# A change to a kernel

A Trainium2 kernel in Tile. Each change is traced through the code before it is run; then its result is given, and at the end why.

## The kernel

This version passes the check below. Parts that the changes do not touch are left out, as marked.

~~~python
import struct
from contextlib import ExitStack
import concourse.bass as bass
import concourse.tile as tile
from concourse import mybir
from concourse.bass import ds
from concourse.masks import make_identity
from concourse._compat import with_exitstack
F32 = mybir.dt.float32
BF16 = mybir.dt.bfloat16
I32 = mybir.dt.int32
U16 = mybir.dt.uint16
# ... lines 13 to 20 left out
P = 128
# ... lines 22 to 25 left out
def common_path(
# ... lines 27 to 35 left out
    b1: bass.AP,
# ... lines 37 to 42 left out
):
    nc = tc.nc
    N, C = x.shape
    E = src.shape[0]
    HC = W.shape[1]
    D = a.shape[0] // 2
    H = HC // D
    HID = W1.shape[1]
    NX = Wg.shape[1]
    KC = C // P
    KH = HID // P
    EPS = 1e-5
    SLOPE = 0.2
    NB = -(-N // P)
# ... lines 57 to 60 left out
    ND, NC, WIN = 14, 4, 40
    NR = WIN - ND
    NS = NC * P
    T = ND + NC
    HT = T // 3
    TW = HC + 2 * H
    FB = 4
    NPH = -(-NB // FB)
    G = P // 4
    RW = C + 4
# ... lines 71 to 75 left out
    const = ctx.enter_context(tc.tile_pool(name="const", bufs=1))
    dram = ctx.enter_context(tc.tile_pool(name="scratch", bufs=1, space=DRAM))
    dram4 = ctx.enter_context(tc.tile_pool(name="scratch4", bufs=4, space=DRAM))
    table = dram.tile([N, TW], F32, name="table")
    keys = dram.tile([NWIN, WIN], I32, name="keys")
# ... lines 81 to 93 left out
    before = const.tile([P, P], F32, name="before")
    nc.vector.tensor_scalar(before, iota_r, iota_p, None, op0=ALU.is_gt)
    ones = const.tile([P, P], F32, name="ones")
    nc.vector.memset(ones, 1.0)
    token = const.tile([P, NB], F32, name="token")
    nc.gpsimd.iota(token, pattern=[[P, NB]], base=0, channel_multiplier=1,
# ... lines 100 to 102 left out
    bd3 = const.tile([3, NX * C], BF16, name="bd3")
# ... lines 104 to 106 left out
    first_f = const.tile([P, NB + 1], F32, name="first_f")
    nc.gpsimd.iota(first_f[:, 0:1], pattern=[[0, 1]], base=0, channel_multiplier=KS,
                   allow_small_or_imprecise_dtypes=True)
    first = const.tile([P, NB + 1], I32, name="first")
    nc.gpsimd.iota(first[:, 0:1], pattern=[[0, 1]], base=0, channel_multiplier=KS)
    cnt = const.tile([P, NB], F32, name="cnt")
    late = const.tile([P, NB, 2], F32, name="late")
    bad = const.tile([P, 3], F32, name="bad")
    src_term = const.tile([P, NB, 2 * H, 3], BF16, name="src_term")
    def rows_of(b):
        return min(P, N - b * P)
    def rsqrt(pool, o, var, name):
        n = list(var.shape)
        ve = pool.tile(n, F32, name=name + "ve")
        nc.vector.tensor_scalar(ve, var, EPS, None, op0=ALU.add)
        gi = pool.tile(n, I32, name=name + "gi")
        nc.vector.tensor_single_scalar(gi, ve.bitcast(I32), 1, op=ALU.logical_shift_right)
        nc.vector.tensor_scalar(gi, gi, -1.0, float(0x5F375A00), op0=ALU.mult, op1=ALU.add)
        g = gi.bitcast(F32)
        sq = pool.tile(n, F32, name=name + "sq")
        for it in range(3):
            nc.vector.tensor_mul(sq, g, g)
            nc.vector.scalar_tensor_tensor(sq, sq, -0.5, ve, op0=ALU.mult, op1=ALU.mult)
            nc.vector.scalar_tensor_tensor(o if it == 2 else g, sq, 1.5, g, op0=ALU.add, op1=ALU.mult)
    def thirds(o, v, pool, name):
        piece = pool.tile([3, v.shape[-1]], BF16, name=name, bufs=1)
        for i in range(3):
            nc.vector.tensor_copy(piece, v)
            if i == 0:
                nc.vector.tensor_scalar(o, piece, ident[:3, 0:1], None, op0=ALU.mult)
            else:
                nc.vector.scalar_tensor_tensor(o, piece, ident[:3, i:i + 1], o, op0=ALU.mult, op1=ALU.add)
            if i < 2:
                nc.vector.tensor_sub(v, v, piece)
    with ExitStack() as edges:
        edges.enter_context(tc.manual_schedule())
        plan = []
        def at(slot, place, fn, *args):
            plan.append((slot, place, len(plan), fn, args))
        kp = edges.enter_context(tc.tile_pool(name="keyp", bufs=2))
        gp = edges.enter_context(tc.tile_pool(name="gath", bufs=6))
        ep = edges.enter_context(tc.tile_pool(name="edge", bufs=2))
        fc = edges.enter_context(tc.tile_pool(name="ffnc", bufs=1))
        fw = edges.enter_context(tc.tile_pool(name="ffnw", bufs=2))
        pfix = edges.enter_context(tc.tile_pool(name="pfix", bufs=1, space=PSUM))
        ps2 = edges.enter_context(tc.tile_pool(name="eps2", bufs=2, space=PSUM))
        pff = edges.enter_context(tc.tile_pool(name="pff", bufs=3, space=PSUM))
        fix = pfix.tile([P, 512], F32, name="fix")
        iota_ps = fix[:, :P]
        nc.vector.tensor_copy(iota_ps, iota_r)
# ... lines 157 to 166 stand in the diff
            nc.sync.dma_start(out=t[:, :E0], in_=v[:E0 * P].rearrange("(p c) -> p c", c=E0))
            return t
        src_i = load_edges("src_i", src, 0x1FFF)
        dst_i = load_edges("dst_i", dst, 0)
        if E > E0 * P:
            with nc.allow_non_contiguous_dma(reason="under 128 edges"):
                for t, v in ((src_i, src), (dst_i, dst)):
                    nc.sync.dma_start(out=t[:E - E0 * P, E0:E0 + 1],
                                      in_=v[E0 * P:].rearrange("(p c) -> p c", c=1))
        w_sb = sp.tile([P, KC, TW], F32, name="w_sb")
        nc.scalar.dma_start(out=w_sb[:, :, :HC], in_=W.rearrange("(k p) c -> p k c", p=P))
        a_bc = sp.tile([P, 2 * D], F32, name="a_bc")
        nc.scalar.dma_start(out=a_bc, in_=a.partition_broadcast(P))
        bias = sp.tile([P, TW], F32, name="bias")
        nc.scalar.dma_start(out=bias[:, :HC], in_=Wb.partition_broadcast(P))
        key0 = src_i
        keya = sp.tile([P, ES], F32, name="keya")
        keyb = sp.tile([P, ES], F32, name="keyb")
        flat = keys.rearrange("n w -> (n w)")
        filler = sp.tile([P, KS - ES], I32, name="filler")
        nc.gpsimd.memset(filler, 0x43FFE000)
        junk1 = sp.tile([P, H], F32, name="junk1")
# ... lines 189 to 192 left out
        def exchange(v, o, d, flip):
# ... lines 194 to 196 left out
            if n:
# ... lines 198 to 200 left out
                pairs.append((a4[:, :, 0, :], hi[0], b4[:, :, 0, :], hi[1]))
            r = ES - n
            if r > d:
# ... lines 204 to 207 left out
                pairs.append((v[:, lo0:lo1], hi[0], o[:, lo0:lo1], hi[1]))
# ... lines 209 to 214 left out
            for c0, c1 in stays:
                if c1 > c0:
                    nc.vector.tensor_copy(o[:, c0:c1], v[:, c0:c1])
        steps = []
        half = 1
        while half < ES:
            d, flip = half, True
            while d:
                steps.append((d, flip))
                d, flip = d // 2, False
            half *= 2
        bufs = [key0.bitcast(F32)] + [keyb if i % 2 == 0 else keya for i in range(len(steps))]
# ... lines 227 to 229 left out
        def keep_keys():
            nc.sync.dma_start(out=by_row[:, :ES], in_=bufs[-1].bitcast(I32))
        bias3 = sp.tile([3, TW], BF16, name="bias3")
        sq = sp.tile([P, KC, H], F32, name="sq")
        top = sp.tile([P, H], F32, name="top")
        junk2 = sp.tile([P, D], F32, name="junk2")
        def columns(k):
            v = bias if k == KC else w_sb[:, k, :]
            for h in range(H):
                for j, av in ((HC + h, a_bc[:, D:]), (HC + H + h, a_bc[:, :D])):
                    nc.vector.scalar_tensor_tensor(junk2, v[:, h * D:(h + 1) * D], 1.0, av,
                                                   op0=ALU.mult, op1=ALU.mult, accum_out=v[:, j:j + 1])
        def bound():
            nc.vector.tensor_mul(sq, w_sb[:, :, HC:HC + H], w_sb[:, :, HC:HC + H])
            p_sq = ps2.tile([P, 512], F32, name="pm")
            for k in range(KC):
                nc.tensor.matmul(p_sq[:, :H], ones, sq[:, k, :], start=(k == 0), stop=(k == KC - 1))
            nc.scalar.activation(top, p_sq[:, :H], AF.Sqrt, scale=1.001 * C)
        def bias_rows():
            nc.vector.tensor_add(bias[:, HC + H:], bias[:, HC + H:], bias[:, HC:HC + H])
            nc.vector.tensor_add(bias[:, HC + H:], bias[:, HC + H:], top)
            nc.vector.tensor_scalar(bias[:, HC:HC + H], top, -1.0, None, op0=ALU.mult)
# ... lines 252 to 304 stand in the diff
            for k in range(KC):
                nc.tensor.transpose(pT[:, k * P:(k + 1) * P], xn[:, k * P:(k + 1) * P], ident)
        def n_turned(b):
            xT = node["xT", b] = wp.tile([P, KC * P], F32, name="xT")
            nc.scalar.copy(xT, node.pop(("pT", b))[:, :KC * P])
        def n_project(b):
            pW = node["pW", b] = pff.tile([P, 512], F32, name="pf")
            xT = node.pop(("xT", b))
            nc.tensor.matmul(pW[:, :TW], ones_bf[:3, :], bias3, start=True, stop=False)
            for k in range(KC):
# ... lines 315 to 336 stand in the diff
            nc.vector.tensor_scalar(fac[:, :, 0, :], z_all, 1.0 - SLOPE, 0.0, op0=ALU.mult, op1=ALU.min)
            nc.vector.tensor_scalar(fac[:, :, 1, :], z_all, SLOPE - 1.0, 0.0, op0=ALU.mult, op1=ALU.min)
            nc.scalar.activation(facf, facf, AF.Exp)
        def node_terms():
            for i in range(3):
                nc.vector.tensor_copy(src_term[:, :, :, i], facf)
                if i < 2:
                    nc.vector.tensor_sub(facf, facf, src_term[:, :, :, i])
        for k in range(KC):
            early(0.1, columns, k)
        early(0.2, bound)
        early(0.3, columns, KC)
# ... lines 349 to 381 stand in the diff
            pre.close()
            wts = edges.enter_context(tc.tile_pool(name="wts", bufs=1))
            wt["w1"] = wts.tile([P, KC, HID], F32, name="w1_sb")
            nc.sync.dma_start(out=wt["w1"], in_=W1.rearrange("(k p) f -> p k f", p=P))
            wt["b1"] = wts.tile([P, KH], F32, name="b1_sb")
            wt["wg"] = wts.tile([P, KH, G], F32, name="wg_sb")
            nc.vector.memset(wt["wg"], 0.0)
            with nc.allow_non_contiguous_dma(reason="small loads"):
                nc.sync.dma_start(out=wt["b1"], in_=b1.rearrange("(j p) -> p j", p=P))
                nc.sync.dma_start(out=wt["wg"][:, :, :NX], in_=Wg.rearrange("(j p) e -> p j e", p=P))
            wt["bg"] = wts.tile([P, NX], F32, name="bg_bc")
            nc.sync.dma_start(out=wt["bg"], in_=bg.partition_broadcast(P))
            wt["wd"] = wts.tile([P, NX * KH * C], F32, name="wd_sb")
# ... lines 395 to 398 left out
        def expert_weights(e):
            wdv = wt["wd"].rearrange("p (e j c) -> p e j c", e=NX, c=C)
            nc.sync.dma_start(out=wdv[:, e], in_=Wd[e].rearrange("(j p) c -> p j c", p=P))
        def expert_bias():
            v = fw.tile([P, KH, 2 * P], F32, name="hT").rearrange("p j t -> p (j t)")[:3, :NX * C]
# ... lines 404 to 411 left out
        win, kept, rows, own, sums, res = {}, {}, {}, {}, {}, {}
        def window(b):
            win[b] = kp.tile([P, WIN], I32, name="win")
            seen["latest"] = "win"
            nc.gpsimd.indirect_dma_start(
                out=win[b], out_offset=None, in_=keys[:, :],
                in_offset=bass.IndirectOffsetOnAxis(ap=first[:, b:b + 1], axis=1))
        def measure(b):
            w = win[b].bitcast(F32)
            mine = kp.tile([P, WIN], F32, name="mine")
            mark = int(0x40000000 + ((b + 1) << 20))
            nc.vector.tensor_scalar(mine, w, of_bits(mark), None, op0=ALU.is_lt, op1=ALU.add,
                                    accum_out=cnt[:, b:b + 1])
            nc.vector.tensor_add(first_f[:, b + 1:b + 2], first_f[:, b:b + 1], cnt[:, b:b + 1])
# ... lines 426 to 432 stand in the diff
            nc.tensor.matmul(p_o[:, 1:2], ones, kept[b]["over"], start=True, stop=True)
        def split(b):
            w = win.pop(b)
            over, p_o = kept[b]["over"], kept[b]["po"]
            nc.vector.tensor_copy(late[:, b, :], p_o)
            base = late[:, b, 0:1]
            stop = kp.tile([P, 1], F32, name="stop")
            nc.vector.tensor_add(stop, base, over)
            rest_i = kp.tile([P, NR], I32, name="rest_i")
            nc.vector.tensor_single_scalar(rest_i, w[:, ND:], 0xFFFFF, op=ALU.bitwise_and)
            rest = kp.tile([P, NR + 1], F32, name="rest")
            nc.vector.tensor_scalar(rest[:, :NR], rest_i, 8192.0, None, op0=ALU.add)
            nc.vector.tensor_copy(rest[:, NR:], base)
            pick = kp.tile([P, NS], F32, name="pick")
            nc.vector.tensor_scalar(pick, iota_s, base, None, op0=ALU.is_ge)
            nc.vector.scalar_tensor_tensor(pick, iota_s, stop, pick, op0=ALU.is_lt, op1=ALU.mult)
            top_i = kp.tile([P, ND], I32, name="top_i")
# ... lines 450 to 458 stand in the diff
            nc.vector.tensor_scalar(cnt, late[:, :, 1], float(NS), None, op0=ALU.is_gt, op1=ALU.max,
                                    accum_out=bad[:, 1:2])
            p_bad = fix[:1, 488:491]
            nc.tensor.matmul(p_bad, ones[:, :1], bad, start=True, stop=True)
            odd_f = fc.tile([1, 1], F32, name="odd_f")
            nc.vector.tensor_reduce(odd_f, p_bad, AX.X, ALU.max)
            nc.vector.tensor_scalar(odd, odd_f, 0.0, None, op0=ALU.is_gt)
        def gather_late(b):
            k = kept[b]
            k["pm"] = ps2.tile([P, 512], F32, name="pm")
            pk = k["pm"][:, :NC * (NR + 1)].rearrange("p (c r) -> p c r", c=NC)
            for c in range(NC):
                nc.tensor.matmul(pk[:, c, :], k["pick"][:, c * P:(c + 1) * P], k["rest"], start=True, stop=True)
        def choose(b):
            k = kept[b]
            loc, dsti = k["loc"], k["dsti"]
            pk = k["pm"][:, :NC * (NR + 1)].rearrange("p (c r) -> p c r", c=NC)
            col = kp.tile([P, NC], F32, name="col")
            nc.vector.tensor_sub(col, slot_of, pk[:, :, NR])
            hit = kp.tile([P, NC, NR], F32, name="hit")
# ... lines 479 to 481 left out
            got = kp.tile([P, NC], F32, name="got")
            nc.vector.tensor_reduce(got, hit, AX.X, ALU.add)
            got_i = kp.tile([P, NC], I32, name="got_i")
            nc.vector.tensor_copy(got_i, got)
            nc.vector.tensor_single_scalar(dsti[:, ND:], got_i, 0x1FFF, op=ALU.bitwise_and)
            nc.vector.tensor_single_scalar(got_i, got_i, 13, op=ALU.logical_shift_right)
            nc.vector.tensor_scalar(loc[:, ND:], got_i, -1.0, None, op0=ALU.add)
        def spread(b):
            k = kept[b]
            pl = k.pop("pm")[:T, 512 - P:]
            nc.tensor.transpose(pl, k["loc"], ident)
            lT = kp.tile([T, P], BF16, name="lT")
            nc.scalar.copy(lT, pl)
            lrow = dram4.tile([T, P], BF16, name="lrow")
            nc.sync.dma_start(out=lrow, in_=lT)
            k["lbc"] = kp.tile([P, T * P], BF16, name="lbc")
            nc.sync.dma_start(out=k["lbc"], in_=lrow.rearrange("t p -> (t p)").partition_broadcast(P))
        def compare(b):
            lbc = kept[b]["lbc"]
            nc.vector.tensor_scalar(lbc, lbc, iota_p, None, op0=ALU.is_equal)
        def factors(b):
            k = kept[b]
            k["ps"] = ps2.tile([P, 512], F32, name="pm")
            p_s = k["ps"][:, :T * 2 * H * 3].rearrange("p (t c) -> p t c", t=T)
            lbc = k.pop("lbc")
            for t in range(T):
                nc.tensor.matmul(p_s[:, t], lbc[:, t * P:(t + 1) * P],
                                 src_term[:, b].rearrange("p a i -> p (a i)"), start=True, stop=True)
        def factor_sums(b):
            k = kept[b]
            k["fs"] = ep.tile([P, T, 2 * H], F32, name="fs")
            p_s = k.pop("ps")[:, :T * 2 * H * 3].rearrange("p (t a i) -> p t a i", t=T, i=3)
            nc.vector.tensor_reduce(k["fs"], p_s, AX.X, ALU.add)
        def fetch(b, q):
            wg = gp.tile([P, HT, TW], F32, name="wg")
            seen["latest"] = "wg"
            for t in range(HT):
                nc.gpsimd.indirect_dma_start(
                    out=wg[:, t, :], out_offset=None, in_=table[:, :],
                    in_offset=bass.IndirectOffsetOnAxis(ap=kept[b]["dsti"][:, q * HT + t:q * HT + t + 1], axis=0))
            rows[b, q] = [wg]
        def owned(b):
            r = rows_of(b)
            own[b] = ep.tile([P, 2, C], F32, name="own")
            nc.sync.dma_start(out=own[b][:r, 0, :], in_=x[b * P:b * P + r, :])
            nc.sync.dma_start(out=own[b][:r, 1, :], in_=table[b * P:b * P + r, :HC])
        def compare_back(b, q):
            hot = ep.tile([P, HT, P], F32, name="hot", bufs=3)
            nc.vector.tensor_tensor(hot, iota_ps.unsqueeze(1).to_broadcast([P, HT, P]),
                                    kept[b]["loc"][:, q * HT:(q + 1) * HT].unsqueeze(2).to_broadcast([P, HT, P]),
                                    op=ALU.is_equal)
            rows[b, q].append(hot)
        def weigh(b, q):
            wg = rows[b, q][0]
            ts = slice(q * HT, (q + 1) * HT)
            w0 = P + (b % 2) * T * H
            p_w = fix[:, w0:w0 + T * H].rearrange("p (t h) -> p t h", h=H)[:, ts, :]
            fe = ep.tile([P, HT, 2 * H], F32, name="fe")
            nc.vector.tensor_mul(fe, kept[b]["fs"][:, ts, :], wg[:, :, HC:])
            nc.vector.tensor_max(p_w, fe[:, :, :H], fe[:, :, H:])
            nc.scalar.copy(wg[:, :, HC:HC + H], p_w)
            wgv = wg[:, :, :HC].rearrange("p t (h d) -> p t h d", d=D)
            nc.vector.tensor_mul(wgv, wgv, p_w.unsqueeze(3).to_broadcast([P, HT, H, D]))
        def add_up(b, q):
            wg, hot = rows.pop((b, q))
            if q == 0:
                sums[b] = ps2.tile([P, HC + H], F32, name="p_a")
            for t in range(HT):
                nc.tensor.matmul(sums[b], hot[:, t, :], wg[:, t, :HC + H],
                                 start=(q == 0 and t == 0), stop=(q * HT + t == T - 1))
        def finish(b):
            kept.pop(b)
            r = rows_of(b)
# ... lines 555 to 562 left out
            xo, wo = own[b][:r, 0, :], own.pop(b)[:r, 1, :]
            p_a = sums.pop(b)
            lone = ep.tile([P, 1], F32, name="lone")
            nc.vector.tensor_scalar(lone[:r], p_a[:r, HC:HC + 1], 0.0, None, op0=ALU.is_equal)
            den = ep.tile([P, H], F32, name="den")
            nc.vector.tensor_scalar(den[:r], p_a[:r, HC:], lone[:r], None, op0=ALU.add)
            nc.vector.reciprocal(den[:r], den[:r])
            nc.vector.scalar_tensor_tensor(xo, wo, lone[:r], xo, op0=ALU.mult, op1=ALU.add)
            for h in range(H):
                hs = slice(h * D, (h + 1) * D)
                nc.vector.scalar_tensor_tensor(o[:, hs], p_a[:r, hs], den[:r, h:h + 1], xo[:, hs],
                                               op0=ALU.mult, op1=ALU.add)
            st = ep.tile([P, 6], F32, name="st2")
            nc.vector.bn_stats(st[:r], o[:, :C])
            nc.vector.bn_aggr(res[k]["mom"][:r, i, :], st[:r])
# ... lines 578 to 586 left out
        nc.vector.tensor_scalar(done, heads[:1], 1.0 / P, None, op0=ALU.mult)
        seen = {}
        idle = fc.tile([1, 1], F32, name="idle")
        def distinct(ins, group):
            if group in seen:
                tc.declare_no_dep(ins, group=group, reason="places are distinct")
            tc.add_to_no_dep_group(group, ins)
            seen[group] = 1
        def apart(group):
            if seen.get("latest") == group:
                nc.gpsimd.memset(idle, 0.0)
            seen["latest"] = group
        def normed(v, name):
            xn = fw.tile([P, C], F32, name=name)
            nc.scalar.activation(xn, v[:, :C], AF.Identity, bias=v[:, C:C + 1], scale=v[:, C + 1:C + 2])
# ... lines 602 to 680 left out
        def g_choose(k):
            bs = blocks_of(k)
            nb = len(bs)
            lg, mx = res[k].pop("lg")[:, :nb], res[k].pop("mx")[:, :nb]
            mxb = mx.unsqueeze(2).to_broadcast([P, nb, NX])
            sx = fw.tile([P, FB], F32, name="sx")[:, :nb]
            nc.vector.tensor_reduce(sx, lg, AX.X, ALU.add)
# ... lines 688 to 690 left out
            nc.vector.tensor_copy(res[k]["rows"][:, :nb, C + 2], mx)
# ... lines 692 to 696 left out
            r = rows_of(bs[-1])
            if r < P:
                nc.vector.memset(oh, 0.0)
            for b0, b1, rr in ((0, nb - 1, P), (nb - 1, nb, r)) if r < P else ((0, nb, P),):
                if b1 > b0:
                    nc.vector.tensor_tensor(oh[:rr, b0:b1], ordb[:rr, b0:b1], mxb[:rr, b0:b1], op=ALU.is_equal)
# ... lines 703 to 708 left out
        def g_place(k):
            nb = len(blocks_of(k))
            oh, pr = res[k].pop("oh"), res[k].pop("pr")
            p_bef = pr[:, :nb * NX].rearrange("p (b e) -> p b e", e=NX)
            p_tot = pr[:, 64:64 + nb * NX].rearrange("p (b e) -> p b e", e=NX)
            at = fw.tile([P, FB + 1, NX], F32, name="at")
# ... lines 715 to 721 left out
            nc.vector.tensor_reduce(place[:, :nb], at[:, :nb], AX.X, ALU.add)
            place_i = res[k]["place"] = fw.tile([P, FB], I32, name="place_i")
            nc.vector.tensor_copy(place_i[:, :nb], place[:, :nb])
        def g_send(k):
            place_i, rr = res[k].pop("place"), res[k].pop("rows")
            for i, b in enumerate(blocks_of(k)):
                r = rows_of(b)
                apart("rows")
                st = nc.gpsimd.indirect_dma_start(
                    out=by_expert[:, :], out_offset=bass.IndirectOffsetOnAxis(ap=place_i[:r, i:i + 1], axis=0),
                    in_=rr[:r, i, :], in_offset=None)
                distinct(st.ins, "rows")
        def pad_lists():
            end_i = fw.tile([1, NX], I32, name="end_i")
            nc.vector.tensor_copy(end_i, count[:1])
            for e in range(NX):
                _, eo = nc.values_load_multi_w_load_instructions(
                    end_i[:, e:e + 1], engines=[SP], min_val=0, max_val=SPARE - P,
                    skip_runtime_bounds_check_because="a list holds N rows at most")
                st = nc.sync.dma_start(out=by_expert[ds(eo[0], P), :], in_=blank)
                distinct(st.ins, "rows")
        def tabulate(k, n, last):
            if last:
                pad_lists()
            full_i = fw.tile([1, NX], I32, name="full_i")
            nc.vector.tensor_scalar(full_i, count[:1], float(P - 1 if last else 0), None, op0=ALU.add)
# ... lines 748 to 753 left out
            nc.vector.tensor_tensor_scan(upto[:, 1:], avail, avail, 0.0, op0=ALU.add, op1=ALU.max)
# ... lines 755 to 762 left out
            nc.vector.tensor_reduce(tab_f[:, 0, :], past[:, :, 1:], AX.X, ALU.add)
# ... lines 764 to 766 left out
            nc.vector.tensor_reduce(tab_f[:, 1, :], pickd, AX.X, ALU.add)
            nc.vector.tensor_add(tab_f[:, 1, :], tab_f[:, 1, :], iota_s[:1, :n])
            if last:
                spare = fw.tile([1, NMAX], F32, name="spare")[:, :n]
                nc.vector.tensor_scalar(spare, tab_f[:, 1, :], -1.0, float(SPARE // P), op0=ALU.mult, op1=ALU.add)
# ... lines 772 to 774 left out
            who = res[k]["who"] = fw.tile([1, NMAX, 2], I32, name="who")
            nc.vector.tensor_scalar(who[:, :n, 0], tab_f[:, 0, :], float(KH * C), None, op0=ALU.mult)
            nc.vector.tensor_scalar(who[:, :n, 1], tab_f[:, 0, :], float(C), None, op0=ALU.mult)
            where = res[k]["where"] = fw.tile([1, NMAX], I32, name="where")
            nc.vector.tensor_scalar(where[:, :n], tab_f[:, 1, :], float(P), None, op0=ALU.mult)
        def w_load(k, t0, nt):
            _, ro = nc.values_load_multi_w_load_instructions(
# ... lines 782 to 789 left out
        def w_turn(k, t0, nt):
            res[k]["wpT", t0] = turn(res[k].pop(("wxn", t0)))
        def w_turned(k, t0, nt):
            res[k]["wxT", t0] = turned(res[k].pop(("wpT", t0)), nt)
        def w_hidden(k, t0, nt, part):
            if part == 0:
                res[k]["whT", t0] = fw.tile([P, KH, 2 * P], F32, name="hT")
            xT = res[k]["wxT", t0] if part == 0 else res[k].pop(("wxT", t0))
            hidden(xT, res[k]["whT", t0], nt, range(part * KH // 2, (part + 1) * KH // 2))
        def w_expert(k, t0, i):
# ... lines 800 to 802 left out
            _, wo = nc.values_load_multi_w_load_instructions(
                who[0:1, t0 + i, 0:1], engines=[PE], min_val=0, max_val=(NX - 1) * KH * C,
                skip_runtime_bounds_check_because=reason)
            _, bo = nc.values_load_multi_w_load_instructions(
                who[0:1, t0 + i, 1:2], engines=[PE], min_val=0, max_val=(NX - 1) * C,
                skip_runtime_bounds_check_because=reason)
            py = res[k]["py", t0, i] = pff.tile([P, 512], F32, name="pf")
            nc.tensor.matmul(py[:, :C], ones_bf[:3, :], bd3[:, ds(bo[0], C)], start=True, stop=False)
            for j in range(KH):
                nc.tensor.matmul(py[:, :C], hT[:, j, i * P:(i + 1) * P],
                                 wt["wd"][:, ds(wo[0] + j * C, C)], start=False, stop=(j == KH - 1))
        def w_out(k, t0, i):
            sr = res[k]["sr", t0]
            if i == 0:
                idx = res[k]["idx", t0] = fw.tile([P, 2], I32, name="idx", bufs=4)
                nc.vector.tensor_copy(idx, sr[:, :, C + 3])
            y = res[k]["y", t0, i] = fw.tile([P, C], F32, name="y", bufs=3)
            nc.vector.scalar_tensor_tensor(y, res[k].pop(("py", t0, i))[:, :C], sr[:, i, C + 2:C + 3], sr[:, i, :C],
                                           op0=ALU.mult, op1=ALU.add)
        def w_send(k, t0, i):
            apart("out")
            st = nc.gpsimd.indirect_dma_start(
                out=out[:, :], out_offset=bass.IndirectOffsetOnAxis(ap=res[k]["idx", t0][:, i:i + 1], axis=0),
                in_=res[k].pop(("y", t0, i)), in_offset=None, bounds_check=N - 1, oob_is_err=False)
# ... lines 827 to 840 stand in the diff
            for q in range(3):
                at(u + q, 30, fetch, b, q)
                at(u + q + 1, 48, compare_back, b, q)
                at(u + q + 1, 50, weigh, b, q)
                at(u + q + 2, 32, add_up, b, q)
            at(u + 5, 14, finish, b)
        at(3 * NB + 1, 90, judge)
        worked = 0
        for k in range(NPH):
            bs = blocks_of(k)
            u = 3 * bs[-1] + 5
            last = k == NPH - 1
# ... lines 853 to 898 left out
        for _, _, _, fn, args in sorted(plan):
            fn(*args)
@with_exitstack
def gat_then_ffn_kernel(
# ... lines 903 to 911 left out
    b1: bass.AP,
# ... lines 913 to 917 left out
):
    keep = ctx.enter_context(tc.tile_pool(name="keep", bufs=1))
    odd = keep.tile([1, 1], I32, name="odd")
    common_path(tc, x, src, dst, W, Wb, a, W1, b1, Wg, bg, Wd, bd, out, odd)
    flag = tc.nc.values_load(odd[0:1, 0:1], min_val=0, max_val=1,
                             skip_runtime_bounds_check_because="a flag, 0 or 1")
    with tc.If(flag > 0):
        general_path(tc, x, src, dst, W, Wb, a, W1, b1, Wg, bg, Wd, bd, out)
@with_exitstack
def general_path(
# ... lines 928 to 936 left out
    b1: bass.AP,
# ... lines 938 to 942 left out
):
    nc = tc.nc
    N, C = x.shape
    E = src.shape[0]
    HC = W.shape[1]
    D = a.shape[0] // 2
    H = HC // D
    HID = W1.shape[1]
    NX = Wg.shape[1]
    KC = C // P
    KH = HID // P
    EPS = 1e-5
    SLOPE = 0.2
    NB = -(-N // P)
    NBP = NB + 1
    EC = -(-E // P)
    G = 4
    NT = -(-((EC * P + NBP * (P - 1)) // P) // G) * G
    DA = D + 1
    TW = H * DA + H
# ... lines 963 to 966 left out
    const = ctx.enter_context(tc.tile_pool(name="g_const", bufs=1))
    dram = ctx.enter_context(tc.tile_pool(name="g_scratch", bufs=1, space=DRAM))
    table = dram.tile([N, TW], F32, name="table")
    slots = dram.tile([P * NT, 2], I32, name="slots")
# ... lines 971 to 979 left out
    nc.vector.memset(eps_t, EPS)
# ... lines 981 to 987 left out
    loc = const.tile([P, NT], F32, name="loc")
# ... lines 989 to 992 left out
    def rows_of(b):
        return min(P, N - b * P)
    def norm_of(pool, stats_in, rows, name):
        st = pool.tile([P, len(stats_in), 6], F32, name=name + "st")
        for i, v in enumerate(stats_in):
            nc.vector.bn_stats(st[:rows, i, :], v)
        mv = pool.tile([P, 2], F32, name=name + "mv")
        nc.vector.bn_aggr(mv[:rows], st[:rows].rearrange("p a s -> p (a s)"))
        rs = pool.tile([P, 1], F32, name=name + "rs")
# ... lines 1002 to 1004 left out
    with ExitStack() as sort:
        sp = sort.enter_context(tc.tile_pool(name="g_sort", bufs=1))
# ... lines 1007 to 1030 left out
        before = sp.tile([P, P], F32, name="before")
        nc.vector.tensor_scalar(before, iota_r, iota_p, None, op0=ALU.is_gt)
# ... lines 1033 to 1037 left out
        for k in range(NBLK):
            c0, c1 = cuts[k], cuts[k + 1]
# ... lines 1040 to 1057 left out
        nc.tensor.matmul(p_pre, before, row, start=True, stop=True)
# ... lines 1059 to 1087 left out
        for k in range(NBLK):
            c0, c1 = cuts[k], cuts[k + 1]
# ... lines 1090 to 1103 left out
            for c in range(c0, c1):
                st = nc.gpsimd.indirect_dma_start(
# ... lines 1106 to 1112 left out
        wp = sort.enter_context(tc.tile_pool(name="g_projw", bufs=3))
        pps = sort.enter_context(tc.tile_pool(name="g_projps", bufs=2, space=PSUM))
# ... lines 1115 to 1120 left out
        for b in range(NB):
# ... lines 1122 to 1124 left out
            mv, rs = norm_of(wp, [xt[:r]], r, "n1")
            xn = wp.tile([P, C], F32, name="xn")
# ... lines 1127 to 1132 left out
            pW = pps.tile([P, HC], F32, name="pW")
            for k in range(KC):
                nc.tensor.matmul(pW[:r], xT[:, k, :r], w_sb[:, k, :], start=(k == 0), stop=(k == KC - 1))
            tb = wp.tile([P, TW], F32, name="tb")
# ... lines 1137 to 1140 left out
            junk = wp.tile([P, D], F32, name="junk")
            for h in range(H):
                nc.vector.scalar_tensor_tensor(junk[:r], tbv[:r, h, :D], 1.0, a_bc[:r, :D],
                                               op0=ALU.mult, op1=ALU.mult,
                                               accum_out=statev[:r, b, H + h:H + h + 1])
                nc.vector.scalar_tensor_tensor(junk[:r], tbv[:r, h, :D], 1.0, a_bc[:r, D:],
                                               op0=ALU.mult, op1=ALU.mult,
                                               accum_out=tb[:r, H * DA + h:H * DA + h + 1])
# ... lines 1149 to 1152 left out
    wts = ctx.enter_context(tc.tile_pool(name="g_wts", bufs=1))
# ... lines 1154 to 1167 left out
    with ExitStack() as edges:
        gp = edges.enter_context(tc.tile_pool(name="g_gath", bufs=3))
        ep = edges.enter_context(tc.tile_pool(name="g_edge", bufs=2))
# ... lines 1171 to 1174 left out
        def scores(t0):
# ... lines 1176 to 1195 left out
            _, blk_of = nc.values_load_multi_w_load_instructions(
# ... lines 1197 to 1251 left out
    with ExitStack() as fin:
        fp = fin.enter_context(tc.tile_pool(name="g_fin", bufs=4))
        for b in range(NB):
# ... lines 1255 to 1270 left out
            mv, rs = norm_of(fp, [av[:, h, :D] for h in range(H)], r, "n2")
            nc.vector.tensor_copy(norm2[:r, b, 0:1], mv[:r, 0:1])
            nc.vector.tensor_copy(norm2[:r, b, 1:2], rs[:r])
    with ExitStack() as ffn:
        fc = ffn.enter_context(tc.tile_pool(name="g_ffnc", bufs=1))
        fw = ffn.enter_context(tc.tile_pool(name="g_ffnw", bufs=2))
        fo = ffn.enter_context(tc.tile_pool(name="g_ffno", bufs=3))
# ... lines 1278 to 1282 left out
        for b0 in range(0, NB, 4):
# ... lines 1284 to 1288 left out
            for b, r in zip(bs, rows):
                xn = fo.tile([P, C], F32, name="xn2", bufs=6)
# ... lines 1291 to 1348 left out
                    py = q2.tile([P, 2, C], F32, name="py")
# ... lines 1350 to 1359 left out
def kernel(**inputs):
# ... lines 1361 to 1367 left out
    for name in _INS:
        a = _np.ascontiguousarray(inputs[name])
        arrays[f"in_{name}_dram"] = a
        args.append(nc.dram_tensor(f"in_{name}_dram", a.shape, _mybir.dt.from_np(a.dtype), kind="ExternalInput").ap())
    for i, (shape, dtype) in enumerate(_OUTS):
        dt = _mybir.dt.from_np(_np.dtype(dtype))
        args.append(nc.dram_tensor(f"out_{i}_dram", shape, dt, kind="ExternalOutput").ap())
# ... lines 1375 to 1379 left out
~~~

## The check

Each version is built for the chip and then run in the instruction-level simulator with its race detector on. The run must end, and the outputs must be finite and agree with the reference within bounds. A version can fail by a data race, a semaphore race, a deadlock, NaN or inf, wrong values, a read of memory that it has not written, or a refusal by the build. The simulator fills memory that was never written with NaN and refuses most reads of bytes that still belong to an earlier tile. Tile gives a tile its slot at its first write; tiles of one tag take their slots in the order in which the code first writes them, while other ready work may be reordered; a deadlock over slots is found when the kernel is built.

## Change 1, to the kernel above

~~~diff
--- before.py
+++ after.py
@@ -157,10 +157,10 @@
         pre = ExitStack()
         sp = pre.enter_context(tc.tile_pool(name="sort", bufs=1))
         wp = pre.enter_context(tc.tile_pool(name="projw", bufs=3))
-        gpool = pre.enter_context(tc.tile_pool(name="projg", bufs=4))
+        gpool = pre.enter_context(tc.tile_pool(name="projg", bufs=3))
         def early(t, fn, *args):
             at((t - TG) / TS, 0, fn, *args)
-        TG, TS = 106.0, 2.0
+        TG, TS = 104.0, 2.0
         def load_edges(name, v, fill):
             t = sp.tile([P, ES], I32, name=name)
             nc.gpsimd.memset(t[:, E0:], fill)
@@ -252,53 +252,58 @@
             nc.vector.tensor_scalar(junk1, top, SPREAD / 2, None, op0=ALU.is_gt, op1=ALU.max,
                                     accum_out=bad[:, 2:3])
             thirds(bias3, bias[:3], sp, "bias_p")
-        sizes = [8, 8, 8, 8, 8, 5]
-        sizes.append(NB - sum(sizes))
-        GB = max(sizes)
-        heads_of = [sum(sizes[:g]) for g in range(len(sizes))]
-        group = [(b0, n) for b0, n in zip(heads_of, sizes) for _ in range(n)]
+        CH, ACT_ST = 4, 16
         z_all = sp.tile([P, NB, H], F32, name="z_all")
+        mv = sp.tile([P, NB, 2], F32, name="mv")
+        rs = sp.tile([P, NB], F32, name="rs")
+        nm = sp.tile([P, NB], F32, name="nm")
         node = {}
-        def load_x(b0):
-            nb = group[b0][1]
-            xg = node["xg", b0] = gpool.tile([P, GB, C], F32, name="xg", bufs=3)
-            nf = nb if rows_of(b0 + nb - 1) == P else nb - 1
-            if nf < nb:
-                nc.gpsimd.memset(xg[:, nf:nb], 0.0)
+        def load_x(name, b0):
+            n = min(NB, b0 + CH) - b0
+            xg = node[name, b0] = gpool.tile([P, CH, C], F32, name=name)
+            nf = n if rows_of(b0 + n - 1) == P else n - 1
+            if nf < n:
+                nc.gpsimd.memset(xg[:, nf:n], 0.0)
                 b = b0 + nf
                 nc.sync.dma_start(out=xg[:rows_of(b), nf, :], in_=x[b * P:b * P + rows_of(b), :])
-            nc.sync.dma_start(out=xg[:, :nf], in_=x[b0 * P:(b0 + nf) * P, :].rearrange("(t p) c -> p t c", p=P))
+            if nf:
+                nc.sync.dma_start(out=xg[:, :nf], in_=x[b0 * P:(b0 + nf) * P, :].rearrange("(t p) c -> p t c", p=P))
+        def chunk(name, b):
+            return node[name, b - b % CH][:, b % CH, :]
         def stats(b):
-            b0, i = group[b][0], b - group[b][0]
-            if i == 0:
-                node["mv", b0] = gpool.tile([P, GB, 2], F32, name="mv")
             st = wp.tile([P, 6], F32, name="st")
-            nc.vector.bn_stats(st, node["xg", b0][:, i, :])
-            nc.vector.bn_aggr(node["mv", b0][:, i, :], st)
-        def scales(b0):
-            nb = group[b0][1]
-            mv = node["mv", b0]
-            rs = node["rs", b0] = gpool.tile([P, GB], F32, name="rs")
-            nm = node["nm", b0] = gpool.tile([P, GB], F32, name="nm")
-            rs, nm = rs[:, :nb], nm[:, :nb]
-            ve = gpool.tile([P, GB], F32, name="n1ve")[:, :nb]
-            gi = gpool.tile([P, GB], I32, name="n1gi")[:, :nb]
-            sq = gpool.tile([P, GB], F32, name="n1sq")[:, :nb]
+            nc.vector.bn_stats(st, chunk("xs", b))
+            nc.vector.bn_aggr(mv[:, b, :], st)
+        sums_x = sp.tile([P, NB], F32, name="sums_x")
+        def act_sum(b):
+            junk = wp.tile([P, C], F32, name="junka", bufs=1)
+            nc.scalar.activation(junk, chunk("xs", b), AF.Identity, accum_out=sums_x[:, b:b + 1])
+        def act_mean(b, n):
+            nc.scalar.mul(mv[:, b:b + n, 0], sums_x[:, b:b + n], 1.0 / C)
+            nc.scalar.mul(sums_x[:, b:b + n], sums_x[:, b:b + n], -(C ** -1.5))
+        def act_var(b):
+            junk = wp.tile([P, C], F32, name="junka", bufs=1)
+            nc.scalar.activation(junk, chunk("xs", b), AF.Square, scale=C ** -0.5,
+                                 bias=sums_x[:, b:b + 1], accum_out=mv[:, b, 1:2])
+        def scales(b0, b1):
+            n = b1 - b0
+            r, m = rs[:, b0:b1], nm[:, b0:b1]
+            ve = sp.tile([P, NB], F32, name="n1ve")[:, :n]
+            gi = sp.tile([P, NB], I32, name="n1gi")[:, :n]
+            sq = sp.tile([P, NB], F32, name="n1sq")[:, :n]
             g = gi.bitcast(F32)
-            yield nc.vector.tensor_scalar(ve, mv[:, :nb, 1], EPS, None, op0=ALU.add)
+            yield nc.vector.tensor_scalar(ve, mv[:, b0:b1, 1], EPS, None, op0=ALU.add)
             yield nc.vector.tensor_single_scalar(gi, ve.bitcast(I32), 1, op=ALU.logical_shift_right)
             yield nc.vector.tensor_scalar(gi, gi, -1.0, float(0x5F375A00), op0=ALU.mult, op1=ALU.add)
             for it in range(3):
                 yield nc.vector.tensor_mul(sq, g, g)
                 yield nc.vector.scalar_tensor_tensor(sq, sq, -0.5, ve, op0=ALU.mult, op1=ALU.mult)
-                yield nc.vector.scalar_tensor_tensor(rs if it == 2 else g, sq, 1.5, g,
+                yield nc.vector.scalar_tensor_tensor(r if it == 2 else g, sq, 1.5, g,
                                                      op0=ALU.add, op1=ALU.mult)
-            yield nc.vector.scalar_tensor_tensor(nm, mv[:, :nb, 0], -1.0, rs, op0=ALU.mult, op1=ALU.mult)
+            yield nc.vector.scalar_tensor_tensor(m, mv[:, b0:b1, 0], -1.0, r, op0=ALU.mult, op1=ALU.mult)
         def n_xn(b):
-            b0, i = group[b][0], b - group[b][0]
             xn = node["xn", b] = wp.tile([P, C], F32, name="xn", bufs=4)
-            nc.scalar.activation(xn, node["xg", b0][:, i, :], AF.Identity,
-                                 bias=node["nm", b0][:, i:i + 1], scale=node["rs", b0][:, i:i + 1])
+            nc.scalar.activation(xn, chunk("xg", b), AF.Identity, bias=nm[:, b:b + 1], scale=rs[:, b:b + 1])
         def n_turn(b):
             pT = node["pT", b] = ps2.tile([P, 512], F32, name="pm")
             xn = node.pop(("xn", b))
@@ -315,22 +320,21 @@
                 nc.tensor.matmul(pW[:, :TW], xT[:, k * P:(k + 1) * P], w_sb[:, k, :],
                                  start=False, stop=(k == KC - 1))
         def n_row(b):
-            b0, i = group[b][0], b - group[b][0]
-            if i == 0:
-                node["tb", b0] = gpool.tile([P, GB, TW], F32, name="tb", bufs=2)
-            nc.scalar.copy(node["tb", b0][:, i, :], node.pop(("pW", b))[:, :TW])
-        def n_store(b, n):
-            b0, i = group[b][0], b - group[b][0]
-            tb = node["tb", b0][:, i:i + n]
-            nc.scalar.copy(z_all[:, b:b + n, :], tb[:, :, HC + H:])
+            if b % CH == 0:
+                node["tb", b] = gpool.tile([P, CH, TW], F32, name="tb")
+            nc.scalar.copy(chunk("tb", b), node.pop(("pW", b))[:, :TW])
+        def n_store(b0):
+            n = min(NB, b0 + CH) - b0
+            tb = node["tb", b0][:, :n]
+            nc.scalar.copy(z_all[:, b0:b0 + n, :], tb[:, :, HC + H:])
             nc.scalar.activation(tb[:, :, HC + H:], tb[:, :, HC:HC + H], AF.Exp, scale=SLOPE)
             nc.scalar.activation(tb[:, :, HC:HC + H], tb[:, :, HC:HC + H], AF.Exp)
-            r = rows_of(b + n - 1)
+            r = rows_of(b0 + n - 1)
             nf = n if r == P else n - 1
             if nf:
-                nc.scalar.dma_start(out=table[b * P:(b + nf) * P, :].rearrange("(t p) c -> p t c", p=P), in_=tb[:, :nf])
+                nc.scalar.dma_start(out=table[b0 * P:(b0 + nf) * P, :].rearrange("(t p) c -> p t c", p=P), in_=tb[:, :nf])
             if nf < n:
-                nc.scalar.dma_start(out=table[(b + nf) * P:(b + nf) * P + r, :], in_=tb[:r, nf, :])
+                nc.scalar.dma_start(out=table[(b0 + nf) * P:(b0 + nf) * P + r, :], in_=tb[:r, nf, :])
         fac = sp.tile([P, NB, 2, H], F32, name="fac")
         facf = fac.rearrange("p b a h -> p b (a h)")
         def node_factors():
@@ -349,33 +353,43 @@
         early(9.1, bias_rows)
         early(6, make_keys)
         early(7, keep_gaps)
-        SORT, NODE = 1.4, 1.7
+        SORT, NODE, XN0 = 1.5, 1.45, 21.0
         for i, (d, flip) in enumerate(steps):
             early(8 + SORT * i, exchange, bufs[i], bufs[i + 1], d, flip)
         early(8 + SORT * len(steps), keep_keys)
         early(60, lambda: nc.sync.dma_start(out=by_expert[SPARE:, :], in_=blank))
+        when = {}
+        n1, n2, n3 = 8, 28, 48 - ACT_ST
+        for b in range(n3):
+            when[b] = 4.5 + 0.6 * b if b < n1 else 10 + 1.0 * (b - n1) if b < n2 else 31 + 1.2 * (b - n2)
+            early(when[b], stats, b)
+        when[48] = 31 + 1.2 * (n3 - n2)
+        early(when[48], stats, 48)
+        for j, b in enumerate(range(n3, 48)):
+            t = 11 + 1.5 * j
+            when[b] = t
+            early(t, act_sum, b)
+            c = b % CH
+            if c == CH - 1:
+                early(t + 0.1, act_mean, b - c, CH)
+            early(11 + 1.5 * (j - c + CH) + 0.7 + 1.5 * c, act_var, b)
+        for b0 in range(0, NB, CH):
+            early(max(0.05 + 0.001 * b0, when[b0] - 9), load_x, "xs", b0)
+        for c0, c1, t in ((0, n1, 9.4), (n1, n2, 30.2), (n2, NB, 56)):
+            todo = scales(c0, c1)
+            for i in range(13):
+                early(t + {0: 0.02, n1: 0.15, n2: 0.3}[c0] * i, next, todo, None)
         for b in range(NB):
-            b0, n = group[b]
-            e = b0 + n - 1
-            t = 5 + NODE * b
-            if b == b0:
-                early(max(0.05, t - 10), load_x, b0)
-            early(t, stats, b)
-            if b == e:
-                todo = scales(b0)
-                for i in range(13):
-                    early(t + 0.1 + 0.25 * i, next, todo, None)
-            t = 5 + NODE * e + 4 + NODE * (b - b0)
+            t = XN0 + NODE * b
+            if b % CH == 0:
+                early(max(0.06, t - 12), load_x, "xg", b)
             early(t, n_xn, b)
             early(t + 1.0, n_turn, b)
-            early(t + 2.4, n_turned, b)
-            early(t + 3.8, n_project, b)
-            early(t + 7.0, n_row, b)
-            mid = b0 + n // 2
-            if b == mid - 1:
-                early(t + 7.1, n_store, b0, mid - b0)
-            if b == e:
-                early(t + 7.1, n_store, mid, b0 + n - mid)
+            early(t + 2.2, n_turned, b)
+            early(t + 3.4, n_project, b)
+            early(t + 6.0, n_row, b)
+            if b % CH == CH - 1 or b == NB - 1:
+                early(t + 6.1, n_store, b - b % CH)
         early(TG - 0.8, node_factors)
         early(TG - 0.5, node_terms)
         def weights():
@@ -426,7 +440,9 @@
             nc.vector.tensor_copy(first[:, b + 1:b + 2], first_f[:, b + 1:b + 2])
             over = kp.tile([P, 1], F32, name="over")
             nc.vector.tensor_scalar(over, cnt[:, b:b + 1], float(-ND), 0.0, op0=ALU.add, op1=ALU.max)
-            kept[b] = {"over": over}
+            dsti = kp.tile([P, T], I32, name="dsti", bufs=5)
+            nc.vector.tensor_single_scalar(dsti[:, :ND], win[b][:, :ND], 0x1FFF, op=ALU.bitwise_and)
+            kept[b] = {"over": over, "dsti": dsti}
         def prefix(b):
             p_o = kept[b]["po"] = fix[:, 480 + 2 * (b % 4):482 + 2 * (b % 4)]
             nc.tensor.matmul(p_o[:, 0:1], before, kept[b]["over"], start=True, stop=True)
@@ -450,9 +466,7 @@
             nc.vector.tensor_single_scalar(top_i, w[:, :ND], 13, op=ALU.logical_shift_right)
             loc = kp.tile([P, T], F32, name="loc", bufs=5)
             nc.vector.tensor_scalar(loc[:, :ND], top_i, float(0x20000 + b * P), None, op0=ALU.subtract)
-            dsti = kp.tile([P, T], I32, name="dsti", bufs=5)
-            nc.vector.tensor_single_scalar(dsti[:, :ND], w[:, :ND], 0x1FFF, op=ALU.bitwise_and)
-            kept[b].update(loc=loc, dsti=dsti, rest=rest, pick=pick)
+            kept[b].update(loc=loc, rest=rest, pick=pick)
         def judge():
             nc.vector.tensor_scalar(cnt, cnt, float(WIN - 1), None, op0=ALU.is_gt, op1=ALU.max,
                                     accum_out=bad[:, 0:1])
@@ -827,14 +841,14 @@
             distinct(st.ins, "out")
         for b in range(NB):
             u = 3 * b
-            at(u - 9, 46, window, b)
-            at(u - 6, 24, measure, b)
-            at(u - 6, 43, prefix, b)
-            at(u - 5, 12, split, b)
-            at(u - 5, 40, gather_late, b)
-            at(u - 4, 16, choose, b)
-            at(u - 3, 40, spread, b)
-            at(u - 1, 26, compare, b)
+            at(u - 6, 46, window, b)
+            at(u - 4, 24, measure, b)
+            at(u - 4, 43, prefix, b)
+            at(u - 3, 12, split, b)
+            at(u - 3, 40, gather_late, b)
+            at(u - 2, 16, choose, b)
+            at(u - 2, 40, spread, b)
+            at(u, 9, compare, b)
             at(u, 42, factors, b)
             at(u + 1, 10, factor_sums, b)
             at(u + 3, 62, owned, b)
~~~

### Trace

1. Hunks in order.
 - Pools: `projg` goes from 4 to 3 buffers, and `TG` from 106 to 104.
 - Node pass: groups of 8 become chunks of `CH` = 4. Tags are `xs`, `xg` and `tb` (3 slots each). `mv`, `rs`, `nm` and `n1*` move to `sp`, and `sums_x` is new there. New ScalarE statistics: `act_sum`, `act_mean`, `act_var`, with tag `junka`.
 - `n_row`/`n_store`: `tb` per chunk, one store per chunk.
 - Plan: new times, `SORT` 1.5, `NODE` 1.45.
 - `measure` now makes `dsti`, and `split` loses it.
 - Edge plan: window, measure, prefix, split, gather_late, choose, spread and compare move later.

2. Sizes. The old list sums to 45 plus `NB - 45`. The new code plans `stats` 0..31 and 48, and ScalarE work for 32..47, with `n3` = 32. For this to cover `range(NB)`, NB must be 49; the chunk heads are then 0, 4, ..., 48, and each has a `when` entry. The exact N is not shown, but the literal 48 agrees with an NB of 49.

3. Are `mv` rows written before `scales` reads them?
 - Blocks 0..7: stats at 4.5..8.7, first scales at 9.4.
 - Blocks 8..27: 10..29, second scales at 30.2.
 - Blocks 28..31: 31..34.6, and 48 at 35.8.
 - Block 32+j: sum at 11+1.5j, variance at 11+1.5j+6.7, so the last is at 40.2. Third scales is at 56.
 All precede their reader. `scales` yields 3+9+1 = 13 times and is advanced 13 times, so `nm` is written.

4. Are `rs` and `nm` ready for `n_xn`? Scales ends at 9.64, 32.0 and 59.6. `n_xn(0)` is at 21, `n_xn(8)` at 32.6, and `n_xn(28)` at 61.6. Yes each time. The one-slot `n1*` tags are reused only after the preceding generator is exhausted.

5. Arithmetic of the ScalarE path. `act_sum` puts S in `sums_x`. `act_mean` for a chunk starting at t runs at t+4.6, after all four sums (last t+4.5) and before the first `act_var` at t+6.7. It writes S/C to the mean and then -S·C^-1.5 in place. `Square` of x·C^-0.5 − S·C^-1.5 is (x−mean)²/C, and its accumulated sum is the biased variance. The mean is taken from `sums_x` before the overwrite. The bias is a [P,1] fp32 SBUF operand, and the Trainium skill's ScalarE page allows a per-partition bias and an accumulator output. Writes to `mv[:, b, 1:2]` by ScalarE and to other rows by VectorE are disjoint.

6. Could the three `xs` slots deadlock? Loads in plan order on the SP queue: 0 (0.05), 4 (0.054), 8 (1), 32 (2), 12 (5), 36 (8), 16 (9), 20 (13), 40 (14), 24 (17), 44 (20), 28 (22), 48 (26.8). Load 32 precedes the readers of chunk 0 in the plan, so it waits for VectorE at 6.3. VectorE needs only loads 0 and 4 up to there, so that closes. Load 12 takes chunk 4's slot after 8.7, and load 36 takes chunk 8's after 13.

7. Load 16 is the dangerous one. Held are 32 (until `act_var(35)`, 22.2), 12 (until `stats(15)`, 17) and 36 (28.2). `load_x("xg", 0)` is also at 9 and was added to the plan later, so it stands behind load 16 on SP. `n_xn(0)` at 21 on ScalarE needs it, and stands before `act_var(35)`. If load 16 had to take chunk 32's slot by strict rotation, a cycle would close. Slots are taken from a free pool at first write, however, so chunk 12's slot serves, and `stats(15)` on VectorE needs nothing behind load 16. No cycle then.

8. The rest under that rule.
 - 20 takes 16's slot (21, VectorE).
 - 40 takes 32's (22.2); by then `xg` 0 has been issued ahead of it.
 - 24 takes 20's (25). 44 takes 36's (28.2); ScalarE's `n_xn(4)` at 26.8 needs `xg` 4, issued at 14.8, ahead.
 - 28 takes 24's (29).
 - 48 takes 40's (34.2) or 28's (34.6). ScalarE's `n_xn(8)` at 32.6 needs `xg` 8, issued at 20.6, ahead.
 Every wait is met. If block 48 is partial, the first write of its tile is a GpSimd memset; order within a tag holds it behind load 28.

9. `xg`: the fourth load, chunk 12, is at 26.4, and chunk 0 is last read at 25.35. Loads recur every 5.8 and so do releases: 16 at 32.2 against `n_xn(7)` at 31.15. It closes.

10. `tb`: rows are copied at t+6.0 and the store for the chunk follows at t+6.1 of its last block. For chunk 48, n = 1; with a partial block nf = 0 and only `tb[:r, 0, :]` goes out. In `load_x`, the new `if nf:` avoids an empty transfer, and the memset covers the padding rows. The last `n_store` is at 21+69.6+6.1 = 96.7, before `node_factors` at 103.2 and the first `fetch` at slot 0 (104).

11. Space: old `xg` is 96C bytes and new `xs` + `xg` is 96C. `tb` falls from 64·TW to 48·TW. `junka` adds 4C and the NB vectors add about 1.6 KiB, while the old small tiles leave. Growth is small or negative.

12. Is `keys` complete before `window(0)`? That stands at slot −6, time 92. `keep_keys` is at 8+1.5·steps: with 10 levels there are 55 steps, giving 90.5. ES is not shown; 11 levels (66 steps) would have put the old store at 100.4, after the old window at 88, and keys would be unwritten in a version that passes. The level count is therefore at most 10, and the order holds.

13. `dsti` in `measure(b)` (3b−4) reads `win[b]`, written at 3b−6 and popped in `split` at 3b−3. `choose` at 3b−2 fills `dsti[:, ND:]` and `fetch` begins at 3b. Its life to 3b+2 spans at most 3 of the 5 buffers. `window(b)` needs `first[:, b]`, from `measure(b−1)` at 3b−7. `win` with 2 slots: b+1 is issued at (3b−3, 46), after `split(b)` at 12.

14. Middle stages: prefix (3b−4,43), split (3b−3,12), gather_late (3b−3,40), choose (3b−2,16), spread (3b−2,40), compare (3b,9), factors (3b,42). Each producer precedes its reader. `lbc` dies at 3b, before `spread(b+1)` at 3b+1.

15. `pm`, two slots: `gather_late(b+1)` at (3b,40) and `factors(b)` at (3b,42) are now both live until `factor_sums(b)` at (3b+1,10). A feed-forward transpose between them would wait on VectorE, whose reduction needs only the factors matmuls already issued. Whether the left-out lines take `pm` there, and what VectorE does in between, is not shown. In `fix`, matmuls are single-shot, so cleared bits harm no sum.

16. Names: `b1` is rebound only as a parameter of `scales`, so `weights` still sees the AP. `group` is used elsewhere only as a parameter.

17. Weighing: values, coverage and plan order close. The riskiest new access is the first write of the `xs` tile for chunk 16, closed by `early(when[b], stats, b)` freeing chunk 12 on VectorE under free-pool slots. The remaining risk is a slot cycle found by the build, there or at `pm`. The forecast is that the version will pass.

Verdict before the run: it passes the check (chance of passing: 75 in 100).

### Result

The version passed the check.

## Why change 1 passed

A near version read memory that it had not written, or went out of bounds:

~~~text
RuntimeError: Attempt to read data for sbuf tensor nm_163 (id: 39) accessed memory that's uninitialized
~~~

From that version to this one:

~~~diff
--- before.py
+++ after.py
@@ -379,5 +379,5 @@
             todo = scales(c0, c1)
             for i in range(13):
-                early(t + (0.02 if c0 == 0 else 0.3) * i, next, todo, None)
+                early(t + {0: 0.02, n1: 0.15, n2: 0.3}[c0] * i, next, todo, None)
         for b in range(NB):
             t = XN0 + NODE * b
~~~

Of the three `scales` batches, the one closest to its first reader is the middle one, blocks 8 to 27. The code decides it: `early` turns each time into a plan slot, and `for _, _, _, fn, args in sorted(plan)` emits in that order, so a read sorted before its write has no producer to wait on. `nm` and `rs` are now whole-run tiles, filled by `scales` and read per block in `n_xn`.

In this version the 13 instructions start at 30.2 and step by 0.15. The last, which writes `nm`, is at 32.0. `n_xn(8)` is at 21 + 1.45 * 8 = 32.6, so it comes after.

The near version stepped this batch by 0.3. The `rs` write fell at 33.5 and the `nm` write at 33.8, both after `n_xn(8)` at 32.6 and the `nm` write also before `n_xn(9)` at 34.05. Its message names `nm_163` as uninitialized. The block is likely 8, since the message gives no index.

The line that prevents this is `early(t + {0: 0.02, n1: 0.15, n2: 0.3}[c0] * i, next, todo, None)`. The other two batches have room: 9.64 before 21, and 59.6 before `n_xn(28)` at 61.6. Neither version was run on a chip.

The trace in hindsight. The forecast was right. Step 4 decided it: it recounted `nm` ready at 32.0 against `n_xn(8)` at 32.6, though step 17 ranked an `xs` slot as riskier.

Step 16 is false in "`b1` is rebound only as a parameter of `scales`": `g_choose` also rebinds it in `for b0, b1, rr in`, local to that function.

Step 2 inferred an NB of 49 and step 12 the level count from lines not printed; step 15 left `pm` open over left-out lines. The pass settles that the build finds no slot cycle at `xs` or `pm`, and that in the simulator blocks and keys are covered.

To carry over. When per-group tiles become whole-run tiles filled in batches under an explicit plan, compute the time of the last instruction of each batch, start plus step times (count - 1), and compare it with the first reader of that batch's columns.
